# A change to a kernel

A Trainium2 kernel in raw Bass. Each change is traced through the code before it is run; then its result is given, and at the end why.

## The inputs

From the reference program:

~~~python
kernel_name = 'mk_seq_postln_d1_jaxref_r8_cdbf9e'
_drawn_inputs = setup_inputs
def setup_inputs(seed: int=0):
    np.random.seed(seed)
    _w = jnp.asarray
    def _L0_attn_setup():
        import jax, jax.numpy as jnp
        import numpy as np
        N_HEADS = 16
        HEAD_DIM = 64
        DIM = 128
        BATCH = 2
        SEQ = 256
        key = jax.random.key(seed)
        ks = jax.random.split(key, 6)
        hd = N_HEADS * HEAD_DIM
        scale_in = 1.0 / np.sqrt(DIM)
        scale_out = 1.0 / np.sqrt(hd)
        return {'x': jax.random.normal(ks[0], (BATCH, SEQ, DIM), dtype=jnp.float32), 'Wq': jax.random.normal(ks[1], (DIM, hd), dtype=jnp.float32) * scale_in, 'Wk': jax.random.normal(ks[2], (DIM, hd), dtype=jnp.float32) * scale_in, 'Wv': jax.random.normal(ks[3], (DIM, hd), dtype=jnp.float32) * scale_in, 'Wo': jax.random.normal(ks[4], (hd, DIM), dtype=jnp.float32) * scale_out, 'bo': jnp.zeros((DIM,), dtype=jnp.float32)}
    _L0_attn_in = _L0_attn_setup()
    def _L0_ffn_setup():
        import jax, jax.numpy as jnp
        import numpy as np
        TOP_K = 2
        key = jax.random.key(seed)
        k1, k2, k3, k4 = jax.random.split(key, 4)
        B, S, H, F, E = (2, 256, 128, 352, 8)
        hidden_states = jax.random.normal(k1, (B, S, H), dtype=jnp.float32)
        wqkv = jax.random.normal(k2, (3 * E, H), dtype=jnp.float32) * 0.02
        w1 = jax.random.normal(k3, (E, 2 * F, H), dtype=jnp.float32) * 0.02
        w2 = jax.random.normal(k4, (E, H, F), dtype=jnp.float32) * 0.02
        return {'hidden_states': hidden_states, 'wqkv': wqkv, 'w1': w1, 'w2': w2}
    _L0_ffn_in = _L0_ffn_setup()
    _d = {'L0_attn_x': _L0_attn_in['x'], 'L0_attn_Wq': _L0_attn_in['Wq'], 'L0_attn_Wk': _L0_attn_in['Wk'], 'L0_attn_Wv': _L0_attn_in['Wv'], 'L0_attn_Wo': _L0_attn_in['Wo'], 'L0_attn_bo': _L0_attn_in['bo'], 'L0_ffn_wqkv': _L0_ffn_in['wqkv'], 'L0_ffn_w1': _L0_ffn_in['w1'], 'L0_ffn_w2': _L0_ffn_in['w2']}
    _x0 = _d['L0_attn_x']
    _d['L0_attn_x'] = jax.random.normal(jax.random.fold_in(jax.random.key(seed), 1), (2, 1024, 128), dtype=_x0.dtype)
    del _x0
    return _d
def setup_inputs(seed=0):
    import zlib
    import numpy as np
    out = dict(_drawn_inputs(seed))
    spreads = {'L0_attn_bo': (0.0, 0.1)}
    factors = {'L0_ffn_wqkv': 8.0, 'L0_ffn_w1': 8.0, 'L0_ffn_w2': 8.0}
    for name, (base, spread) in spreads.items():
        noise = np.random.default_rng([zlib.crc32(name.encode()), seed]).standard_normal(out[name].shape)
        drawn = base * np.exp(spread * noise) if base else spread * noise
        out[name] = jnp.asarray(drawn.astype(out[name].dtype))
    for name, factor in factors.items():
        out[name] = (out[name] * factor).astype(out[name].dtype)
    return out
~~~

## The kernel

This version passes the check below. Parts that the changes do not touch are left out, as marked.

~~~python
from contextlib import ExitStack
import concourse.bass as bass
from concourse import mybir
ALU = mybir.AluOpType
ACT = mybir.ActivationFunctionType
AX = mybir.AxisListType
F32 = mybir.dt.float32
F32R = mybir.dt.float32r
F16 = mybir.dt.float16
I32 = mybir.dt.int32
P = 128
B, S, D = 2, 1024, 128
H, HD = 16, 64
E, F = 8, 352
T = B * S // P
TB = S // P
PAIRS = B * H // 2
VW = 2 * HD + 1
EPS = 1e-5
SCALE = HD ** -0.5
EXP_BIAS = 4.0
V_TOP = 32768.0
QK_TOP = 4096.0
XW_TOP = 16384.0
MAX_UNIT = 32768.0
QK_UNIT = QK_TOP / (D * XW_TOP * XW_TOP)
V_UNIT = V_TOP / (D * XW_TOP * XW_TOP)
CH = 8
PCH = 2 * CH
HALF = PAIRS // 2
LEAD_S = 3
LEAD_M = 14
PRO_MISC = 9
PRO_V = T
assert LEAD_M + 2 == PRO_V
JOBS = {0: ("values", 0), 1: ("maxima", 1), 2: ("project", 0), 4: ("project", 1), 6: ("project", 2), 8: ("project", 3),
        10: ("maxima", 0), 11: ("turn", 0), 12: ("add", 0), 13: ("turn", 1), 14: ("add", 1), 15: ("values", 1)}
FRONT_JOBS = {(9, 15): ("turnx", 0), (10, 9): ("turnx", 1), (10, 15): ("mix", 0), (11, 0): ("mix", 1), (13, 0): ("rank", 0)}
FRONT_WORK = (("vector", 9, 0, "statistics", 0), ("vector", 9, 0, "statistics", 1), ("vector", 9, 1, "statistics", 2),
              ("vector", 9, 2, "spread", 0), ("vector", 9, 2, "spread", 1),
              ("pool", 9, 5, "widen", 0), ("vector", 9, 6, "halve", 0),
              ("pool", 9, 9, "root", 0), ("pool", 9, 9, "root", 1), ("pool", 9, 10, "root", 2), ("pool", 9, 11, "root", 3),
              ("scalar", 9, 12, "apply", 0), ("scalar", 9, 14, "apply", 1), ("scalar", 10, 1, "apply", 2), ("scalar", 10, 4, "apply", 3),
              ("scalar", 10, 7, "rows", 0), ("scalar", 10, 10, "rows", 1), ("scalar", 10, 13, "rows", 2), ("scalar", 11, 1, "rows", 3),
              ("pool", 11, 5, "multiply", 0), ("vector", 11, 7, "top", 0), ("pool", 11, 11, "subtract", 0),
              ("vector", 11, 11, "sums", 0), ("vector", 11, 12, "invert", 0), ("pool", 11, 13, "values", 0),
              ("vector", 11, 15, "sums", 1), ("pool", 12, 3, "ratio", 0), ("vector", 12, 2, "best", 0),
              ("pool", 12, 6, "margin", 0), ("pool", 12, 6, "match", 0), ("vector", 12, 6, "first", 0),
              ("pool", 12, 10, "match", 1), ("vector", 12, 9, "second", 0), ("pool", 12, 13, "match", 2),
              ("vector", 12, 12, "first", 1), ("pool", 13, 0, "match", 3), ("pool", 13, 0, "count", 0),
              ("pool", 13, 1, "share", 0), ("vector", 13, 2, "total", 0), ("pool", 13, 5, "share", 1),
              ("vector", 13, 5, "weight", 0), ("pool", 13, 6, "over", 0), ("vector", 13, 6, "tally", 0),
              ("pool", 13, 9, "summed", 0), ("vector", 13, 8, "tally", 1), ("pool", 13, 12, "place", 0),
              ("vector", 13, 11, "where", 0), ("pool", 13, 15, "where", 1), ("pool", 15, 9, "passed", 0),
              ("vector", 15, 10, "owner", 0), ("pool", 15, 14, "owner", 1))
SEND_AT = {divmod(PCH * 14 + (8 * n) // 3, PCH): n for n in range(12)}
LATE_WORK = {0: (("values", 0),), 1: (("sums", 1), ("ratio", 0), ("best", 0), ("margin", 0)),
             2: (("match", 0), ("first", 0), ("match", 1)), 3: (("second", 0), ("match", 2), ("first", 1)),
             4: (("match", 3), ("count", 0)), 5: (("share", 0), ("total", 0)), 6: (("share", 1), ("weight", 0)),
             7: (("over", 0), ("tally", 0), ("summed", 0)), 8: (("tally", 1), ("place", 0)),
             9: (("where", 0), ("where", 1)), 10: (("passed", 0), ("owner", 0), ("owner", 1))}
LATE_RANK = 6
LATE_LOGITS = 3
LATE_SEND = 8
FRONT_SCALAR = {(11, 10): "products", (12, 5): "logits"}
PIECES = ((0, 3), (3, 6), (6, 8))
PAD = 4
NBB = T + E - 1
ROW = D + 2
NOWHERE = 1 << 20
F_CHUNKS = [(0, 128), (128, 128), (256, 96)]
def jobs_of(pp):
    def has(kind, k):
        if kind == "project":
            return pp + 2 < PAIRS
        if kind == "maxima":
            return k == 1 or pp + 1 < PAIRS
        if kind == "values":
            return pp < HALF
        return pp > 0
    own = {slot: job for slot, job in JOBS.items() if has(*job)}
    own.update({slot: job for (pair, slot), job in FRONT_JOBS.items() if pair == pp})
    left = [(slot, *own[slot]) for slot in sorted(own)]
    return {slot: (kind, k, number) for number, (slot, kind, k) in enumerate(left)}
def first_job(pp):
    return PRO_MISC + sum(len(jobs_of(i)) for i in range(pp))
def front_job(kind, k):
    for (pair, slot), job in FRONT_JOBS.items():
        if job == (kind, k):
            return first_job(pair) + jobs_of(pair)[slot][2]
def projected(pp):
    return first_job(pp) + 1 + max(number for kind, _, number in jobs_of(pp).values() if kind == "project")
def spreads(a, pairs):
    return 96 * pairs - (64 if a == 0 else 0)
def value_tile(j):
    batch, j = divmod(j, 2 * TB)
    h, i = divmod(j, TB)
    return batch * TB + i, h
class Front:
    def __init__(self, nc, ctx, y, v):
        sb = lambda name, shape, dt: ctx.enter_context(nc.sbuf_tensor(name, shape, dt))
        sem = lambda name: ctx.enter_context(nc.semaphore(name))
        self.y = y
        first_values = v
        end = 4 * E * F
        self.w1 = first_values[:, 0:end].bitcast(F32).rearrange("p (e f) -> p e f", e=E)
        self.x1T = first_values[:, end:end + 2 * S].bitcast(F32)
        end += 2 * S
        self.prod = first_values[:, end:end + 2 * TB * E * E].bitcast(F32).rearrange("p (t e f) -> p t e f", e=E, f=E)
        end += 2 * TB * E * E
        self.pv = first_values[:, end:end + 2 * TB * E * E].bitcast(F32).rearrange("p (t e f) -> p t e f", e=E, f=E)
        self.stats = sb("stats", [P, T, 6], F32)
        self.mv = sb("mv", [P, T, 2], F32)
        self.rstd = sb("rstd", [P, T], F32)
        self.square = sb("square", [P, T], F32)
        self.shift = sb("shift", [P, T], F32)
        self.wg = sb("wg", [P, 3 * E], F32)
        self.mixed = sb("mixed", [P, TB, 3 * E], F32)
        self.g = sb("g", [P, 8, TB, E], F32)
        self.one = sb("one", [P, 5, TB], F32)
        self.rank = sb("rank", [P, E], F32)
        self.hot = sb("hot", [P, 2, TB, E], F32)
        self.chosen = sb("chosen", [P, PAD + TB, E], F32)
        self.cum = sb("cum", [P, 2, PAD + TB, E], F32)
        self.before = sb("before", [P, P], F32)
        self.ones = sb("ones", [P, P], F32)
        self.steps128 = sb("steps128", [P, TB], F32)
        self.block_no = sb("block_no", [P, NBB], F32)
        self.below = sb("below", [P, E, E], F32)
        self.ranked = sb("ranked", [P, TB * E + E], F32)
        self.over = sb("over", [P, E, TB], F32)
        self.tally = sb("tally", [P, 3, E], F32)
        self.summed = sb("summed", [P, E, E], F32)
        self.place = sb("place", [P, TB, E], F32)
        self.picked = sb("picked", [P, 2, TB, E], F32)
        self.where = sb("where", [P, 2, TB], F32)
        self.where_i = sb("where_i", [P, B, 2, TB], I32)
        self.passed = sb("passed", [1, NBB, E], F32)
        self.owner = sb("owner", [1, NBB], F32)
        self.owner_i = sb("owner_i", [1, B * NBB], I32)
        self.rows = [sb("rows0", [P, 2, TB, ROW], F32)]
        self.s_wg, self.s_w1, self.s_const, self.s_gexp = sem("s_wg"), sem("s_w1"), sem("s_const"), sem("s_gexp")
        self.s_chain = {"vector": sem("s_vector_chain"), "pool": sem("s_pool_chain")}
        self.s_part = [{"vector": sem("s_vector_part"), "pool": sem("s_pool_part"), "scalar": sem("s_scalar_part")},
                       {"vector": sem("s_late_part")}]
        self.s_sent = [sem("s_sent0"), sem("s_sent1")]
        self.steps = {"vector": 0, "pool": 0}
    def then(self, engine, name, ins):
        self.steps[name] += 1
        ins.then_inc(self.s_chain[name], 1)
        engine.wait_ge(self.s_chain[name], self.steps[name])
    def number(self, kind, k):
        return [work[3:] for work in FRONT_WORK].index((kind, k))
    def parts_before(self, b, name, number):
        if b == 1:
            return number - self.number("multiply", 0)
        return sum(work[0] == name for work in FRONT_WORK[:number])
    def wait_before(self, engine, b, number):
        for name, done in self.s_part[b].items():
            before = self.parts_before(b, name, number)
            if before:
                engine.wait_ge(done, before)
    def wait_part(self, engine, b, kind, k):
        number = self.number(kind, k)
        name = FRONT_WORK[number][0] if b == 0 else "vector"
        engine.wait_ge(self.s_part[b][name], self.parts_before(b, name, number + 1))
FRONT_CONSTANTS = 9
def front_constant(nc, pool, f, k):
    if k == 0:
        nc.gpsimd.memset(f.ones[:], 1.0).then_inc(f.s_const, 1)
    if k == 1:
        pool.wait_ge(f.s_const, 1)
        nc.gpsimd.affine_select(out=f.before[:], in_=f.ones[:], compare_op=ALU.is_gt, fill=0.0, base=0,
                                pattern=[[1, P]], channel_multiplier=-1).then_inc(f.s_const, 1)
    if k == 2:
        nc.gpsimd.memset(f.below[:], 1.0).then_inc(f.s_const, 1)
    if k == 3:
        pool.wait_ge(f.s_const, 3)
        nc.gpsimd.affine_select(out=f.below[:], in_=f.below[:], compare_op=ALU.is_gt, fill=0.0, base=0,
                                pattern=[[1, E], [-1, E]], channel_multiplier=0).then_inc(f.s_const, 1)
    if k == 4:
        nc.gpsimd.iota(f.steps128[:], pattern=[[P, TB]], base=0, channel_multiplier=0,
                       allow_small_or_imprecise_dtypes=True).then_inc(f.s_const, 1)
    if k == 5:
        nc.gpsimd.iota(f.block_no[:], pattern=[[1, NBB]], base=0, channel_multiplier=0,
                       allow_small_or_imprecise_dtypes=True).then_inc(f.s_const, 1)
    if k == 6:
        nc.gpsimd.iota(f.rank[:], pattern=[[-1, E]], base=E, channel_multiplier=0,
                       allow_small_or_imprecise_dtypes=True).then_inc(f.s_const, 1)
    if k == 7:
        nc.gpsimd.memset(f.chosen[:, 0:PAD, :], 0.0).then_inc(f.s_const, 1)
    if k == 8:
        nc.gpsimd.memset(f.cum[:, :, 0:PAD, :], 0.0).then_inc(f.s_const, 1)
def row_ids(nc, f, b, done):
    for k in range(2):
        nc.gpsimd.iota(f.rows[b][:, k, :, D:D + 1].rearrange("p t c -> p (t c)").bitcast(I32), pattern=[[2 * P, TB]],
                       base=2 * S * b + k, channel_multiplier=2).then_inc(done, 1)
HALF_ONE = 0x5F3759DF
REFINED = 3
def root_of(nc, unit, then, f, tiles, step):
    variance, root, square = f.mv[:, tiles, 1], f.rstd[:, tiles], f.square[:, tiles]
    if step == 0:
        return unit.tensor_scalar(root.bitcast(I32), square.bitcast(I32), -1.0, float(HALF_ONE), ALU.mult, ALU.add)
    then(unit.tensor_tensor(square, root, root, ALU.mult))
    then(unit.tensor_tensor(square, square, variance, ALU.mult))
    then(unit.tensor_scalar(square, square, -0.5, 1.5, ALU.mult, ALU.add))
    return unit.tensor_tensor(root, root, square, ALU.mult)
def halve_of(nc, f, tiles):
    return nc.vector.tensor_scalar(f.square[:, tiles].bitcast(I32), f.mv[:].bitcast(I32)[:, tiles, 1], 1, None,
                                   ALU.logical_shift_right)
def shift_of(nc, unit, then, f, tiles):
    then(unit.tensor_tensor(f.shift[:, tiles], f.mv[:, tiles, 0], f.rstd[:, tiles], ALU.mult))
    return unit.tensor_scalar(f.shift[:, tiles], f.shift[:, tiles], -1.0, None, ALU.mult)
def statistics_of(nc, f, tiles):
    for t in tiles:
        ins = nc.vector.bn_stats(f.stats[:, t, :], f.y[:, t, :])
    return ins
def spread_of(nc, f, tiles):
    for t in tiles:
        ins = nc.vector.bn_aggr(f.mv[:, t, :], f.stats[:, t, :])
    return ins
def front_part(nc, engine, name, f, b, kind, k):
    unit = nc.gpsimd if name == "pool" else nc.vector
    then = lambda ins: f.then(engine, name, ins)
    tiles = slice(b * TB, (b + 1) * TB)
    full = [P, TB, E, E]
    across = lambda x: x.unsqueeze(3).broadcast_to(full)
    along = lambda x: x.unsqueeze(2).broadcast_to(full)
    each = lambda x: x.unsqueeze(2).broadcast_to([P, x.shape[1], E])
    both = lambda x: x.unsqueeze(1).broadcast_to([P, 2, TB, E])
    ranks = f.rank[:].unsqueeze(1).broadcast_to([P, TB, E])
    g, one, hot, prod = f.g, f.one, f.hot, f.prod
    def compared(out, left, right, op):
        if name == "vector":
            return unit.tensor_tensor(out, left, right, op)
        then(unit.tensor_tensor(out, left, right, ALU.subtract))
        return unit.tensor_scalar(out, out, 0.0, None, op)
    f.wait_before(engine, b, f.number(kind, k))
    if kind == "statistics":
        last = statistics_of(nc, f, range(b * TB + PIECES[k][0], b * TB + PIECES[k][1]))
    if kind == "spread":
        last = spread_of(nc, f, range(b * TB + 4 * k, b * TB + 4 * k + 4))
    if kind == "widen":
        last = unit.tensor_scalar(f.mv[:, tiles, 1], f.mv[:, tiles, 1], EPS, None, ALU.add)
    if kind == "halve":
        last = halve_of(nc, f, tiles)
    if kind == "root":
        last = root_of(nc, unit, then, f, tiles, k)
        if k == REFINED:
            then(last)
            last = shift_of(nc, unit, then, f, tiles)
    if kind == "apply":
        for t in range(b * TB + 2 * k, b * TB + 2 * k + 2):
            if name == "scalar":
                last = nc.scalar.activation(f.y[:, t, :], f.y[:, t, :], ACT.Identity, bias=f.shift[:, t:t + 1],
                                            scale=f.rstd[:, t:t + 1])
                continue
            last = unit.tensor_scalar(f.y[:, t, :], f.y[:, t, :], f.rstd[:, t:t + 1], f.shift[:, t:t + 1],
                                      ALU.mult, ALU.add)
    if kind == "rows":
        slot, half = divmod(k, 2)
        src = f.y[:, b * TB + 4 * half:b * TB + 4 * half + 4, :]
        dst = f.rows[b][:, slot, 4 * half:4 * half + 4, 0:D]
        last = nc.scalar.copy(dst, src) if name == "scalar" else unit.tensor_copy(dst, src)
    if kind == "multiply":
        last = unit.tensor_tensor(prod, across(f.mixed[:, :, 0:E]), along(f.mixed[:, :, E:2 * E]), ALU.mult)
    if kind == "top":
        last = unit.tensor_reduce(g[:, 0], prod, AX.X, ALU.max)
    if kind == "subtract":
        last = unit.tensor_tensor(prod, prod, across(g[:, 0]), ALU.subtract)
    if kind == "values":
# ... lines 272 to 318 left out
    if kind == "weight":
        last = unit.tensor_reduce(f.rows[b][:, :, :, D + 1], f.picked[:], AX.X, ALU.add)
    if kind == "over":
        totals = f.ranked[:, TB * E:TB * E + E]
# ... lines 323 to 346 left out
def front_at(nc, engine, name, f, pp, s):
    for on, pair, step, kind, k in FRONT_WORK:
        if (on, pair, step) == (name, pp, s):
            front_part(nc, engine, name, f, 0, kind, k)
def send_row(nc, f, io, b, n):
    t, slot = divmod(n, 2)
    nc.gpsimd.indirect_dma_start(
        io["sorted"][:, :], bass.IndirectOffsetOnAxis(f.where_i[:, b, slot, t:t + 1], 0),
        f.rows[b][:, slot, t, :], None).then_inc(f.s_sent[b], 16)
def front_mix(nc, f, out, tiles):
    for i in tiles:
        mm = nc.tensor.matmul(out[:, i * 3 * E:(i + 1) * 3 * E], f.x1T[:, i * P:(i + 1) * P], f.wg[:], start=True, stop=True)
    return mm
def front_rank(nc, f, out):
    nc.tensor.matmul(out[:, 0:TB * E], f.before[:], f.chosen[:, PAD:, :].rearrange("p t e -> p (t e)"),
                     start=True, stop=False)
    nc.tensor.matmul(out[:, 0:TB * E], f.ones[:], f.cum[:, 0, PAD - 1:PAD + TB - 1, :].rearrange("p t e -> p (t e)"),
                     start=False, stop=True)
    return nc.tensor.matmul(out[:, TB * E:TB * E + E], f.ones[:], f.cum[:, 0, PAD + TB - 1, :], start=True, stop=True)
def front_exp(nc, act, f, b, kind):
    f.wait_part(act, b, "subtract" if kind == "products" else "margin", 0)
    part = f.prod if kind == "products" else f.g[:, 4]
    nc.scalar.activation(part, part, ACT.Exp).then_inc(f.s_gexp, 1)
def attention(nc, io, mem):
    f = mem["front"]
    with ExitStack() as ctx:
        sb = lambda name, shape, dt: ctx.enter_context(nc.sbuf_tensor(name, shape, dt))
        sem = lambda name: ctx.enter_context(nc.semaphore(name))
# ... lines 375 to 402 left out
        sps = ctx.enter_context(nc.psum_tensor("sps", [P, 2, 1024], F32))
        mps = ctx.enter_context(nc.psum_tensor("mps", [P, 1024], F32))
        pair_bank = ctx.enter_context(nc.psum_tensor("pair_bank", [P, 2, 512], F32))
        ops, misc = pair_bank[:, 0, :], pair_bank[:, 1, :]
        early_mps = [mps[:], pair_bank[:].rearrange("p n c -> p (n c)")]
        O = ops[:, 0:4 * (HD + 1)].rearrange("p (q c) -> p q c", c=HD + 1)
# ... lines 409 to 434 left out
        def _(sp):
            def spread_head(par, a, hi=hi, lo=lo):
                r = slice(HD * a, HD * a + HD)
                for dst, src in ((q_hh[0:HD, par, a, :], hi[r, 0, :]), (q_hh[HD:P, par, a, :], hi[r, 0, :]),
                                 (q_lm[0:HD, par, a, :], lo[r, 0, :]), (k_hl[0:HD, par, a, :], hi[r, 1, :]),
                                 (k_hl[HD:P, par, a, :], lo[r, 1, :]), (k_h1[0:HD, par, a, :], hi[r, 1, :])):
                    sp.dma_start(dst, src).then_inc(s_head[a], 16)
# ... lines 442 to 459 left out
            for pp in range(PAIRS):
# ... lines 461 to 472 left out
                if pp == 1:
                    sp.wait_ge(s_pad, 2)
                    sp.dma_start(io["sorted"].rearrange("(n p) c -> p n c", p=P),
                                 mem["pad"][:].unsqueeze(1).broadcast_to([P, B * NBB, ROW])).then_inc(mem["s_padded"], 16)
                if pp in (9, 10, 11, 12):
                    sp.wait_ge(s_pv, PCH * HALF)
# ... lines 479 to 521 left out
            def three_products(out, a, b):
                a_hi, a_lo = a
                b_hi, b_lo = b
                nc.tensor.matmul(out, a_hi, b_hi, start=True, stop=False)
                nc.tensor.matmul(out, a_hi, b_lo, start=False, stop=False)
                return nc.tensor.matmul(out, a_lo, b_hi, start=False, stop=True)
            def values_of(j, out):
                t, h = value_tile(j)
                x, w = slice(t * P, (t + 1) * P), slice(h * 512, (h + 1) * 512)
                return three_products(out, (xT_hi[:, x], xT_lo[:, x]), (w_hi[:, 2, w], w_lo[:, 2, w]))
            def early_values(j):
                if j >= 4:
                    pe.wait_ge(s_v32, j - 3)
                else:
                    pe.wait_ge(s_used, 5 + j)
                values_of(j, sps[:, j // 2 % 2, j % 2 * 512:(j % 2 + 1) * 512]).then_inc(s_vps, 1)
            def project(pp, k, out):
                batch, it = divmod(pp, HALF)
                x = slice(batch * S + k % 2 * 512, batch * S + k % 2 * 512 + 512)
                w = slice(it * P, (it + 1) * P)
                return three_products(out, (w_hi[:, k // 2, w], w_lo[:, k // 2, w]), (xT_hi[:, x], xT_lo[:, x]))
            def turn_maxima(a, job, items):
                pe.wait_ge(s_mx, items)
                pe.wait_ge(s_used, job)
                nc.tensor.transpose(misc[0:TB, 0:P], mx[:, a, :], mem["ident"][:]).then_inc(s_misc, 1)
            def turn_output(par, half, job, units):
                pe.wait_ge(s_oevac, units)
                pe.wait_ge(s_used, job)
                for q in range(4):
                    mm = nc.tensor.transpose(misc[:, q * P:(q + 1) * P], mem["ao"][:, par, 4 * half + q, :],
                                             mem["ident"][:])
                mm.then_inc(s_misc, 1)
            def turn_tokens(half, job):
                f.wait_part(pe, 0, "apply", 2 * half + 1)
                pe.wait_ge(s_used, job)
                for q in range(4):
                    mm = nc.tensor.transpose(misc[:, q * P:(q + 1) * P], mem["y"][:, 4 * half + q, :], mem["ident"][:])
                mm.then_inc(s_misc, 1)
            def project_output(par, job, loads):
                pe.wait_ge(s_wo, loads)
                pe.wait_ge(s_used, job)
                for q in range(4):
                    mm = nc.tensor.matmul(misc[:, q * P:(q + 1) * P], aoT[:, q, :], mem["wo"][:, par, :],
                                          start=True, stop=True)
                mm.then_inc(s_misc, 1)
# ... lines 567 to 659 left out
        def _(act):
            def exps(n):
                act.wait_ge(s_scores, n + 1)
                nc.scalar.activation(p32[:, n % 4, :], sps[:, n % 2, :], ACT.Exp, bias=EXP_BIAS, scale=escale[:, 0:1])
                nc.scalar.activation(ph[:, n % 4, :], sps[:, n % 2, :], ACT.Exp, bias=EXP_BIAS,
                                     scale=escale[:, 0:1]).then_inc(s_exp, 1)
            def send_max(par, a, jobs, sent):
                act.wait_ge(s_used, jobs)
                if sent:
                    act.wait_ge(s_negm, sent)
                act.dma_start(q_lm[HD:HD + 1, par, a, :], negm[:, a, :]).then_inc(s_negm, 16)
            def round_piece(k, job, pairs, src=misc[:], hi=hi):
                if pairs and k == 0:
                    for a in range(2):
                        act.wait_ge(s_head[a], spreads(a, pairs))
                act.wait_ge(s_misc, job + 1)
                nc.scalar.activation(hi[:, k // 2, k % 2 * 512:(k % 2 + 1) * 512], src, ACT.Copy,
                                     scale=QK_UNIT).then_inc(s_hi, 1)
            def take_turned(job):
                act.wait_ge(s_misc, job + 1)
                nc.scalar.activation(aoT[:].rearrange("p q t -> p (q t)"), misc[:], ACT.Copy,
                                     scale=vinv[:, 0:1]).then_inc(s_used, 1)
            def value_rows(j):
                t, h = value_tile(j)
                return v[:, t, h * H // 2:(h + 1) * H // 2, 0:HD]
            def early_high_values(j):
                act.wait_ge(s_vps, j + 1)
                if j >= 4:
                    act.wait_ge(s_vlo, j - 3)
                src = sps[:, j // 2 % 2, j % 2 * 512:(j % 2 + 1) * 512]
                nc.scalar.activation(value_rows(j), src.rearrange("p (h c) -> p h c", c=HD), ACT.Copy,
                                     scale=V_UNIT).then_inc(s_vhi, 1)
                nc.scalar.activation(v32[:, j % 4, :], src, ACT.Copy, scale=V_UNIT).then_inc(s_v32, 1)
            def high_values(j, job):
                act.wait_ge(s_misc, job + 1)
                nc.scalar.activation(value_rows(j), misc[:].rearrange("p (h c) -> p h c", c=HD), ACT.Copy,
                                     scale=V_UNIT).then_inc(s_vhi, 1)
            def high_weights(k):
                nc.scalar.activation(w_hi[:, k, :], w_raw[k], ACT.Copy, scale=scales[:, k + 1:k + 2]).then_inc(s_whi, 1)
# ... lines 699 to 717 left out
            act.wait_ge(s_xlo, 2)
            act.wait_ge(s_scaled, 2)
            for n in range(LEAD_S):
                if n == 2:
                    act.wait_ge(s_vlo, PRO_V)
                exps(n)
            value = PRO_V
            for pp in range(PAIRS):
                par = pp % 2
                jobs, job = jobs_of(pp), first_job(pp)
                for s in range(PCH):
                    kind, k, number = jobs.get(s - 1, (None, 0, 0))
                    if kind == "maxima":
                        send_max(par if k else 1 - par, k, job + number + 1, 32 * pp + (16 if k else 32))
                    if PCH * pp + s + LEAD_S < PAIRS * PCH:
                        exps(PCH * pp + s + LEAD_S)
                    kind, k, number = jobs.get(s, (None, 0, 0))
                    if kind == "project":
                        round_piece(k, job + number, pp + 2)
                    if kind == "turn":
                        take_turned(job + number)
                    if kind == "values":
                        high_values(value, job + number)
                        value += 1
                    front_at(nc, act, "scalar", f, pp, s)
                    if (pp, s) in FRONT_SCALAR:
                        front_exp(nc, act, f, 0, FRONT_SCALAR[pp, s])
            act.wait_ge(s_negm, 16 * 2 * PAIRS)
        @block.gpsimd
        def _(pool):
            def low_parts(n):
                pool.wait_ge(s_exp, n + 1)
                nc.gpsimd.tensor_tensor(pl[:, n % 4, :], p32[:, n % 4, :], ph[:, n % 4, :],
                                        ALU.subtract).then_inc(s_subp, 1)
            nc.gpsimd.memset(mem["ident"][:], 0.0).then_inc(s_zero, 1)
            pool.wait_ge(s_zero, 1)
            nc.gpsimd.affine_select(out=mem["ident"][:], in_=mem["ident"][:], compare_op=ALU.not_equal, fill=1.0,
                                    base=0, pattern=[[-1, P]], channel_multiplier=1).then_inc(s_ident, 1)
            nc.gpsimd.memset(mem["pad"][:], 0.0).then_inc(s_pad, 1)
            pool.wait_ge(s_pad, 1)
            nc.gpsimd.memset(mem["pad"][:, D:D + 1].bitcast(I32), NOWHERE).then_inc(s_pad, 1)
            pool.wait_ge(s_pad, 2)
            nc.gpsimd.memset(k_h1[HD:HD + 1], MAX_UNIT).then_inc(s_init, 1)
            pool.wait_ge(s_init, 1)
            for k in range(FRONT_CONSTANTS):
                front_constant(nc, pool, f, k)
            row_ids(nc, f, 0, mem["s_ids"])
            def early_low_values(j):
                t, h = value_tile(j)
                rows = v[:, t, h * H // 2:(h + 1) * H // 2, :]
                pool.wait_ge(s_v32, j + 1)
                nc.gpsimd.tensor_tensor(rows[:, :, HD + 1:VW], v32[:, j % 4, :].rearrange("p (h c) -> p h c", c=HD),
                                        rows[:, :, 0:HD], ALU.subtract).then_inc(s_vlo, 1)
            pool.wait_ge(s_bound, 2)
            pool.wait_ge(s_w[2], 16)
            nc.gpsimd.tensor_scalar(w32[:], w_raw[2], scales[:, 3:4], None, ALU.mult).then_inc(s_wv32, 1)
            pool.wait_ge(s_whi, 3)
            pool.wait_ge(s_wv32, 1)
            nc.gpsimd.tensor_tensor(w_lo[:, 2, :], w32[:], w_hi[:, 2, :], ALU.subtract).then_inc(s_wvlo, 1)
            pool.wait_ge(s_x, 16)
            pool.wait_ge(s_bo, 16)
            nc.gpsimd.tensor_tensor(mem["y"][:], mem["y"][:], bo[:].unsqueeze(1).broadcast_to([P, T, D]),
                                    ALU.add).then_inc(s_xbo, 1)
            for j in range(PRO_V):
                early_low_values(j)
            for pp in range(PAIRS):
                for s in range(PCH):
                    low_parts(PCH * pp + s)
                    if (pp, s) == (11, 5):
                        pool.wait_ge(s_used, front_job("mix", 1) + 1)
                    if (pp, s) == (13, 6):
                        pool.wait_ge(s_used, front_job("rank", 0) + 1)
                    front_at(nc, pool, "pool", f, pp, s)
                    if (pp, s) in SEND_AT:
                        if SEND_AT[pp, s] == 0:
                            pool.wait_ge(mem["s_padded"], 16)
                            pool.wait_ge(mem["s_ids"], 2)
                            f.wait_part(pool, 0, "rows", 3)
                            f.wait_part(pool, 0, "weight", 0)
                            f.wait_part(pool, 0, "where", 1)
                        send_row(nc, f, io, 0, SEND_AT[pp, s])
        @block.vector
        def _(dve):
            def reduce_max(item):
                pp, i = divmod(item, PCH)
                dve.wait_ge(s_maxmm, item + 1)
                src = early_mps[item % 2] if item < LEAD_M else mps[:]
                nc.vector.tensor_reduce(mx[:, i // TB, i % TB:i % TB + 1], src, AX.X, ALU.max).then_inc(s_mx, 1)
            def low_values(j):
                t, h = value_tile(j)
                rows = v[:, t, h * H // 2:(h + 1) * H // 2, :]
                dve.wait_ge(s_vhi, j + 1)
                nc.vector.scalar_tensor_tensor(
                    out=rows[:, :, HD + 1:VW], in0=misc[:].rearrange("p (h c) -> p h c", c=HD), scalar=V_UNIT,
                    in1=rows[:, :, 0:HD], op0=ALU.mult, op1=ALU.subtract)\
                    .then_inc(s_used, 1)
            def rest_of_piece(k, pieces, src=misc[:], hi=hi, lo=lo):
                dve.wait_ge(s_hi, pieces)
                cols = slice(k % 2 * 512, (k % 2 + 1) * 512)
                nc.vector.scalar_tensor_tensor(out=lo[:, k // 2, cols], in0=src, scalar=QK_UNIT,
                                               in1=hi[:, k // 2, cols], op0=ALU.mult,
                                               op1=ALU.subtract).then_inc(s_used, 1)
            def negate_maxima(a, job, sent):
                if sent is not None:
                    dve.wait_ge(s_negm, sent)
                dve.wait_ge(s_misc, job + 1)
                nc.vector.tensor_scalar(negm[:, a, :], misc[0:TB, 0:P], -1.0 / MAX_UNIT, None,
                                        ALU.mult).then_inc(s_used, 1)
            def add_output(pp, half, job):
                dve.wait_ge(s_misc, job + 1)
                tiles = slice(pp // HALF * TB + 4 * half, pp // HALF * TB + 4 * half + 4)
                y = mem["y"][:, tiles, :]
                nc.vector.tensor_tensor(y, misc[:].rearrange("p (q d) -> p q d", q=4), y, ALU.add).then_inc(s_used, 1)
            def normalise(par, a, half, unit):
                dve.wait_ge(s_pv, 4 * unit + 4)
                nc.vector.reciprocal(rec[:], O[:, :, HD]).then_inc(s_rec, 1)
                dve.wait_ge(s_rec, unit + 1)
                nc.vector.tensor_tensor(mem["ao"][:, par, 4 * half:4 * half + 4, a * HD:(a + 1) * HD], O[:, :, 0:HD],
                                        rec[:].unsqueeze(2).broadcast_to([P, 4, HD]),
                                        ALU.mult).then_inc(s_oevac, 1)
            def take_front(kind, half, job):
                dve.wait_ge(s_misc, job + 1)
                if kind == "turnx":
                    nc.vector.tensor_copy(f.x1T[:, 512 * half:512 * half + 512], misc[:]).then_inc(s_used, 1)
                if kind == "mix":
                    nc.vector.tensor_copy(f.mixed[:, 4 * half:4 * half + 4, :].rearrange("p t c -> p (t c)"),
                                          misc[:, half * 12 * E:(half + 1) * 12 * E]).then_inc(s_used, 1)
                if kind == "rank":
                    nc.vector.tensor_copy(f.ranked[:], misc[:, 0:TB * E + E]).then_inc(s_used, 1)
                dve.wait_ge(s_used, job + 1)
            def low_inputs(batch):
                x = slice(batch * S, (batch + 1) * S)
                dve.wait_ge(s_xhi, batch + 1)
                nc.vector.scalar_tensor_tensor(out=xT_lo[:, x], in0=xT[:, x], scalar=scales[:, 0:1], in1=xT_hi[:, x],
                                               op0=ALU.mult, op1=ALU.subtract).then_inc(s_xlo, 1)
            def low_weights(k):
                dve.wait_ge(s_whi, k + 1)
                nc.vector.scalar_tensor_tensor(out=w_lo[:, k, :], in0=w_raw[k], scalar=scales[:, k + 1:k + 2],
                                               in1=w_hi[:, k, :], op0=ALU.mult, op1=ALU.subtract).then_inc(s_wlo, 1)
            nc.vector.memset(v[:, :, :, HD:HD + 1].rearrange("p t h o -> p (t h) o"), 1.0).then_inc(s_ones, 1)
            for column, loaded, part in ((1, s_w[0], w_raw[0]), (0, s_xT, xT), (2, s_w[1], w_raw[1]), (3, s_w[2], w_raw[2])):
                dve.wait_ge(loaded, 16)
                nc.vector.tensor_reduce(tops[:, column:column + 1], part, AX.X, ALU.max,
                                        apply_absolute_value=True).then_inc(s_top, 1)
            nc.vector.memset(ones4[:], 1.0).then_inc(s_four, 1)
            dve.wait_ge(s_ones, 1)
            dve.wait_ge(s_topT, 1)
            nc.vector.tensor_reduce(highest[:], misc[0:4, 0:P], AX.X, ALU.max).then_inc(s_high, 1)
            dve.wait_ge(s_high, 1)
            dve.wait_ge(s_ident, 1)
            nc.vector.tensor_scalar(spread_tops[:], mem["ident"][0:4, 0:4], highest[:, 0:1], None,
                                    ALU.mult).then_inc(s_high, 1)
            dve.wait_ge(s_alltop, 1)
# ... lines 871 to 928 left out
def mixture(nc, io, mem):
    f = mem["front"]
    YB = 16
    FINAL = NBB + 8
    PARTS = 8 + REFINED
    with ExitStack() as ctx:
        sb = lambda name, shape, dt: ctx.enter_context(nc.sbuf_tensor(name, shape, dt))
        sem = lambda name: ctx.enter_context(nc.semaphore(name))
        y = mem["y"]
        f.rows.append(sb("rows1", [P, 2, TB, ROW], F32))
        aoT = sb("aoT2", [P, 2, 512], F32)
        w1 = f.w1
# ... lines 941 to 943 left out
        w2 = sb("w2", [P, E, 3, D], F32)
        xb = sb("xb", [P, NBB, ROW], F32)
        x_hi = sb("x_hi", [P, 2, P], F32R)
        x_lo = sb("x_lo", [P, 2, P], F32R)
# ... lines 948 to 952 left out
        bank = ctx.enter_context(nc.psum_tensor("bank", [P, 8, 512], F32))
# ... lines 954 to 961 left out
        s_turn, s_taken, s_mixmm, s_mixed = sem("s_turn"), sem("s_taken"), sem("s_mixmm"), sem("s_mixed")
        s_rank, s_ranked, s_ids = sem("s_rank"), sem("s_ranked"), sem("s_ids1")
        s_spread, s_root, s_shifted, s_rows1 = sem("s_spread"), sem("s_root"), sem("s_shifted"), sem("s_rows1")
        s_normed = [sem("s_normed_act"), sem("s_normed_dve")]
# ... lines 966 to 981 left out
            def fetch_block(i):
                sp.dma_start(xb[:, i % NBB, :], io["sorted"][i * P:(i + 1) * P, :]).then_inc(s_xb[i % NBB], 16)
            def fetch_home(k):
                sp.dma_start(back[:, 4 * k:4 * k + 4], io["home"][4 * k * 2 * P:(4 * k + 4) * 2 * P, :].rearrange(
                    "(t p s) d -> p t s d", p=P, s=2)).then_inc(s_back[k], 16)
            out = io["out"].rearrange("b (t p) d -> p (b t) d", p=P)
            def store(k):
                sp.wait_ge(s_final, min(4 * k + 4, T - 2))
                if k == 3:
                    sp.wait_ge(s_final_dve, 1)
                sp.dma_start(out[:, 4 * k:4 * k + 4, :], y[:, 4 * k:4 * k + 4, :]).then_inc(s_out, 16)
# ... lines 993 to 1033 left out
            def turn_block(i):
                pe.wait_ge(s_xb[i % NBB], 16 * (i // NBB) + 16)
                if i >= 2:
                    pe.wait_ge(s_xlo, i - 1)
                nc.tensor.transpose(x_of(i), xb[:, i % NBB, 0:D], mem["ident"][:]).then_inc(s_xt, 1)
            def hidden(i, owner_of):
                pe.wait_ge(s_xlo, i + 1)
                if i >= 2:
                    pe.wait_ge(s_he, i - 1)
                for out, o in ((a_of(i), 0), (g_of(i), F)):
                    w_hi = w1_hi[:, bass.ds(owner_of, 1), o:o + F].rearrange("p e f -> p (e f)")
                    w_lo = w1_lo[:, bass.ds(owner_of, 1), o:o + F].rearrange("p e f -> p (e f)")
                    nc.tensor.matmul(out, x_hi[:, i % 2, :], w_hi, start=True, stop=False)
                    nc.tensor.matmul(out, x_hi[:, i % 2, :], w_lo, start=False, stop=False)
                    mm = nc.tensor.matmul(out, x_lo[:, i % 2, :], w_hi, start=False, stop=True)
                mm.then_inc(s_h, 1)
            def turn_hidden(i):
                pe.wait_ge(s_he, i + 1)
                if i >= 1:
                    pe.wait_ge(s_heT, i)
                for c, (off, n) in enumerate(F_CHUNKS):
                    tr = nc.tensor.transpose(heT_bank[0:n, c * P:(c + 1) * P], he[:, i % 2, off:off + n], mem["ident"][:])
                tr.then_inc(s_het, 1)
# ... lines 1057 to 1090 left out
        def _(act):
            def high_weights(e):
                nc.scalar.copy(w1_hi[:, e, :], w1[:, e, :]).then_inc(s_whi, 1)
# ... lines 1094 to 1100 left out
                high_weights(e)
            act.wait_ge(s_spread, 1)
            nc.scalar.activation(f.rstd[:, TB:], f.mv[:, TB:, 1], ACT.Sqrt, bias=EPS).then_inc(s_root, 1)
            act.wait_ge(s_shifted, 1)
            for t in range(TB, TB + 4):
                ins = nc.scalar.activation(y[:, t, :], y[:, t, :], ACT.Identity, bias=f.shift[:, t:t + 1],
                                           scale=f.rstd[:, t:t + 1])
            ins.then_inc(s_normed[0], 1)
            for half in range(2):
                act.wait_ge(s_turn, half + 1)
                nc.scalar.copy(f.x1T[:, half * 512:(half + 1) * 512], tps[:, half, :]).then_inc(s_taken, 1)
            act.wait_ge(s_mixmm, 1)
            nc.scalar.copy(f.mixed[:].rearrange("p t c -> p (t c)"), mps).then_inc(s_mixed, 1)
            front_exp(nc, act, f, 1, "products")
            def take_block(i):
                act.wait_ge(s_xt, i + 1)
                if i >= 2:
                    act.wait_ge(s_h, i - 1)
                nc.scalar.copy(x_hi[:, i % 2, :], x_of(i)).then_inc(s_xhi, 1)
            def silus(i):
                act.wait_ge(s_h, i + 1)
                if i >= 2:
                    act.wait_ge(s_he, i - 1)
                nc.scalar.activation(silu[:, i % 2, :], a_of(i), ACT.Silu).then_inc(s_silu, 1)
            def take_hidden(i):
                act.wait_ge(s_het, i + 1)
                if i >= 2:
                    act.wait_ge(s_ymm, i - 1)
                nc.scalar.copy(heT[:, i % 2, 0:2 * P], heT_bank[:, 0:2 * P])
                nc.scalar.copy(heT[0:F - 2 * P, i % 2, 2 * P:], heT_bank[0:F - 2 * P, 2 * P:]).then_inc(s_heT, 1)
            def weigh(i):
                act.wait_ge(s_ymm, i + 1)
                if i >= YB:
                    act.wait_ge(s_gone[(i - YB) % NBB], 16 * ((i - YB) // NBB + 1))
                nc.scalar.activation(yb[:, i % YB, :], y_bank, ACT.Copy,
                                     scale=xb[:, i % NBB, D + 1:D + 2]).then_inc(s_yb, 1)
            def apply_norm(t):
                act.wait_ge(s_ready, 1)
                nc.scalar.activation(y[:, t, :], y[:, t, :], ACT.Identity, bias=f.shift[:, t:t + 1],
                                     scale=f.rstd[:, t:t + 1]).then_inc(s_final, 1)
            take_block(0)
            take_block(1)
            for i in range(B * NBB + 2):
                if i < B * NBB:
                    silus(i)
                if i + 2 < B * NBB:
                    take_block(i + 2)
                if 1 <= i < B * NBB + 1:
                    take_hidden(i - 1)
                if i >= 2:
                    weigh(i - 2)
                if i == LATE_LOGITS:
                    front_exp(nc, act, f, 1, "logits")
                if FINAL + PARTS <= i < FINAL + PARTS + TB // 2:
                    apply_norm(2 * (i - FINAL - PARTS))
                    apply_norm(2 * (i - FINAL - PARTS) + 1)
            for k in (2, 3):
                act.wait_ge(s_spread, k)
                nc.scalar.activation(f.rstd[:, 4 * k:4 * k + 4], f.mv[:, 4 * k:4 * k + 4, 1], ACT.Sqrt,
                                     bias=EPS).then_inc(s_root, 1)
            for k in (2, 3):
                act.wait_ge(s_shifted, k)
                for t in range(4 * k, 4 * k + (4 if k == 2 else 2)):
                    nc.scalar.activation(y[:, t, :], y[:, t, :], ACT.Identity, bias=f.shift[:, t:t + 1],
                                         scale=f.rstd[:, t:t + 1]).then_inc(s_final, 1)
        @block.gpsimd
        def _(pool):
            for n in range(len(SEND_AT), 2 * TB):
                send_row(nc, f, io, 0, n)
            row_ids(nc, f, 1, s_ids)
            for slot in range(2):
                for half in range(2):
                    pool.wait_ge(s_normed[half], 1)
                    nc.gpsimd.tensor_copy(f.rows[1][:, slot, 4 * half:4 * half + 4, 0:D],
                                          y[:, TB + 4 * half:TB + 4 * half + 4, :]).then_inc(s_rows1, 1)
            def send_rows():
                pool.wait_ge(s_ids, 2)
                pool.wait_ge(s_rows1, 4)
                f.wait_part(pool, 1, "weight", 0)
                f.wait_part(pool, 1, "where", 1)
                for n in range(2 * TB):
                    send_row(nc, f, io, 1, n)
            for i in range(B * NBB):
                if i == LATE_SEND:
                    send_rows()
                pool.wait_ge(s_yb, i + 1)
                nc.gpsimd.indirect_dma_start(
                    io["home"][:, :], bass.IndirectOffsetOnAxis(xb[:, i % NBB, D:D + 1].bitcast(I32), 0),
                    yb[:, i % YB, :], None, bounds_check=2 * T * P - 1, oob_is_err=False).then_inc(s_gone[i % NBB], 16)
        @block.vector
        def _(dve):
            def add_output(half):
                tiles = slice(TB + 4 * half, TB + 4 * half + 4)
                dve.wait_ge(s_wout, half + 1)
                f.then(dve, "vector", nc.vector.tensor_tensor(y[:, tiles, :], bank[:, 3 + half, :].rearrange(
                    "p (q d) -> p q d", q=4), y[:, tiles, :], ALU.add))
            def low_weights(e):
                dve.wait_ge(s_whi, e + 1)
                nc.vector.tensor_tensor(w1_lo[:, e, :], w1[:, e, :], w1_hi[:, e, :], ALU.subtract).then_inc(s_wlo, 1)
            then = lambda ins: f.then(dve, "vector", ins)
            part = lambda kind, k=0: front_part(nc, dve, "vector", f, 1, kind, k)
            def factors(tiles, n):
                dve.wait_ge(s_root, n)
                then(nc.vector.reciprocal(f.rstd[:, tiles], f.rstd[:, tiles]))
                then(nc.vector.scalar_tensor_tensor(out=f.shift[:, tiles], in0=f.mv[:, tiles, 0], scalar=-1.0,
                                                    in1=f.rstd[:, tiles], op0=ALU.mult, op1=ALU.mult))
            def apply_here(tiles):
                for t in tiles:
                    ins = nc.vector.tensor_scalar(y[:, t, :], y[:, t, :], f.rstd[:, t:t + 1], f.shift[:, t:t + 1],
                                                  ALU.mult, ALU.add)
                return ins
            low_weights(0)
            add_output(0)
            then(statistics_of(nc, f, range(TB, TB + 4)))
            add_output(1)
            then(statistics_of(nc, f, range(TB + 4, T)))
            spread_of(nc, f, range(TB, T)).then_inc(s_spread, 1)
            low_weights(1)
            factors(slice(TB, T), 1)
            nc.vector.tensor_copy(f.square[:, 0:1], f.shift[:, TB:TB + 1]).then_inc(s_shifted, 1)
            apply_here(range(TB + 4, T)).then_inc(s_normed[1], 1)
            for e in range(2, E):
                low_weights(e)
            dve.wait_ge(s_mixed, 1)
            part("multiply")
            part("top")
            part("subtract")
            def take_ranks():
                dve.wait_ge(s_rank, 1)
                nc.vector.tensor_copy(f.ranked[:], rank_bank).then_inc(s_ranked, 1)
                dve.wait_ge(s_ranked, 1)
            def split_block(i):
                dve.wait_ge(s_xhi, i + 1)
                nc.vector.tensor_tensor(x_lo[:, i % 2, :], x_of(i), x_hi[:, i % 2, :], ALU.subtract).then_inc(s_xlo, 1)
            def gated(i):
                dve.wait_ge(s_silu, i + 1)
                if i >= 2:
                    dve.wait_ge(s_het, i - 1)
                nc.vector.tensor_tensor(he[:, i % 2, :], silu[:, i % 2, :], g_of(i), ALU.mult).then_inc(s_he, 1)
            def final_part(b, step):
                if step < 4:
                    k, slot = 2 * b + step // 2, step % 2
                    group = slice(4 * k, 4 * k + 4)
                    dve.wait_ge(s_back[k], 16)
                    f.then(dve, "vector", nc.vector.tensor_tensor(y[:, group, :], y[:, group, :], back[:, group, slot, :], ALU.add))
                if step in (4, 5):
                    k = 2 * b + step - 4
                    then(statistics_of(nc, f, range(4 * k, 4 * k + 4)))
                if step == 6:
                    then(spread_of(nc, f, range(b * TB, (b + 1) * TB)))
                if step >= 7:
                    if step == 7:
                        then(nc.vector.tensor_scalar(f.mv[:, b * TB:(b + 1) * TB, 1], f.mv[:, b * TB:(b + 1) * TB, 1],
# ... lines 1254 to 1283 left out
def bass_transformer_layer_moe(nc, x, xT, Wq, Wk, Wv, Wo, bo, wqkvT, w1T, w2T, out):
    io = dict(x=x, xT=xT, Wq=Wq, Wk=Wk, Wv=Wv, Wo=Wo, bo=bo, wqkvT=wqkvT, w1T=w1T, w2T=w2T, out=out)
    io["sorted"] = nc.dram_tensor("sorted", [B * NBB * P, ROW], F32, kind="Internal").ap()
    io["home"] = nc.dram_tensor("home", [2 * T * P, D], F32, kind="Internal").ap()
    with ExitStack() as ctx:
        sb = lambda name, shape, dt: ctx.enter_context(nc.sbuf_tensor(name, shape, dt))
        mem = {
            "pad": sb("pad", [P, ROW], F32),
            "s_padded": ctx.enter_context(nc.semaphore("s_padded")),
            "ident": sb("ident", [P, P], F32),
# ... lines 1294 to 1298 left out
            "s_ids": ctx.enter_context(nc.semaphore("s_ids")),
# ... lines 1300 to 1304 left out
def kernel(L0_attn_x, L0_attn_Wq, L0_attn_Wk, L0_attn_Wv, L0_attn_Wo, L0_attn_bo, L0_ffn_wqkv, L0_ffn_w1, L0_ffn_w2):
# ... lines 1306 to 1319 left out
    for name, a in ins.items():
        a = np.ascontiguousarray(a)
        arrays[f"in_{name}"] = a
        args.append(nc.dram_tensor(f"in_{name}", a.shape, mybir.dt.from_np(a.dtype), kind="ExternalInput").ap())
    args.append(nc.dram_tensor("out_0", (B, S, D), F32, kind="ExternalOutput").ap())
# ... lines 1325 to 1328 left out
~~~

## The check

Each version is built for the chip and then run in the instruction-level simulator with its race detector on. The run must end, and the outputs must be finite and agree with the reference within bounds. A version can fail by a data race, a semaphore race, a deadlock, NaN or inf, wrong values, a read of memory that it has not written, or a refusal by the build. The simulator fills memory that was never written with NaN and refuses most reads of bytes that still belong to an earlier tile.

## Change 1, to the kernel above

~~~diff
--- before.py
+++ after.py
@@ -66,7 +66,7 @@
 PIECES = ((0, 3), (3, 6), (6, 8))
 PAD = 4
 NBB = T + E - 1
-ROW = D + 2
+ROW = D + 16
 NOWHERE = 1 << 20
 F_CHUNKS = [(0, 128), (128, 128), (256, 96)]
 def jobs_of(pp):
@@ -192,6 +192,7 @@
     if k == 8:
         nc.gpsimd.memset(f.cum[:, :, 0:PAD, :], 0.0).then_inc(f.s_const, 1)
 def row_ids(nc, f, b, done):
+    nc.gpsimd.memset(f.rows[b][:, :, :, D + 2:ROW].rearrange("p k t c -> p (k t) c"), 0.0).then_inc(done, 1)
     for k in range(2):
         nc.gpsimd.iota(f.rows[b][:, k, :, D:D + 1].rearrange("p t c -> p (t c)").bitcast(I32), pattern=[[2 * P, TB]],
                        base=2 * S * b + k, channel_multiplier=2).then_inc(done, 1)
@@ -791,7 +792,7 @@
                     if (pp, s) in SEND_AT:
                         if SEND_AT[pp, s] == 0:
                             pool.wait_ge(mem["s_padded"], 16)
-                            pool.wait_ge(mem["s_ids"], 2)
+                            pool.wait_ge(mem["s_ids"], 3)
                             f.wait_part(pool, 0, "rows", 3)
                             f.wait_part(pool, 0, "weight", 0)
                             f.wait_part(pool, 0, "where", 1)
@@ -1174,7 +1175,7 @@
                     nc.gpsimd.tensor_copy(f.rows[1][:, slot, 4 * half:4 * half + 4, 0:D],
                                           y[:, TB + 4 * half:TB + 4 * half + 4, :]).then_inc(s_rows1, 1)
             def send_rows():
-                pool.wait_ge(s_ids, 2)
+                pool.wait_ge(s_ids, 3)
                 pool.wait_ge(s_rows1, 4)
                 f.wait_part(pool, 1, "weight", 0)
                 f.wait_part(pool, 1, "where", 1)
~~~

### Trace

1. The hunks in order.
   - `ROW = D + 2` becomes `D + 16`, so 130 becomes 144. It touches `pad`, `sorted`, `rows0`, `rows1` and `xb`.
   - `row_ids` gains a Pool memset of columns 130 to 143 of `f.rows[b]`, with one increment on `done`.
   - The wait before the first send on `mem["s_ids"]` goes from 2 to 3.
   - The wait on the mixture's `s_ids` in `send_rows` goes from 2 to 3.

2. Does any user of `ROW` keep the old width? The DRAM tensor is `[B * NBB * P, ROW]`, which is 46*128 = 5888 rows of 144. The fill views it as `"(n p) c -> p n c"`, giving [128, 46, 144]. Its source, `mem["pad"][:].unsqueeze(1).broadcast_to([P, B * NBB, ROW])`, has the same shape. `send_row` sends `f.rows[b][:, slot, t, :]`, 144 elements, into rows of 144. `fetch_block` fills `xb[:, i % NBB, :]`, 144, from a [128, 144] slice. All printed widths follow the constant.

3. Who writes the new columns before they are read? In `pad`, `nc.gpsimd.memset(mem["pad"][:], 0.0)` covers all 144, then column 128 gets `NOWHERE`. The SP fill waits `s_pad` at 2, so both writes are complete. In `rows[b]`, columns 0 to 127 come from the `rows` parts or the mixture's `tensor_copy`, 128 from the iotas, 129 from `weight`, and 130 to 143 from the new memset. No column is left unwritten.

4. Is the memset operand legal? The slice is [128, 2, 8, 14] with steps 1152, 144 and 1. Merging k and t works because 8*144 = 1152, giving [128, 16, 14] with steps 144 and 1. It is fp32 in SBUF on Pool, starting at element 130, byte 520, a multiple of 4. Partitions remain dim 0. Legal.

5. Can the memset collide with its Pool neighbours? The following iotas write `D:D + 1`, column 128 only, for k = 0 and 1. The memset writes bytes 520 to 575 of each 576-byte row, the iota bytes 512 to 515, and `weight` bytes 516 to 519. Scalar copies write bytes 0 to 511. These are disjoint, so missing waits between them expose nothing. In attention the preceding instructions are the front constants in other tensors. In mixture they are sends from `rows[0]`, which only read `rows0`, while the memset writes `rows1`.

6. Do the counts still close? Batch 0: `row_ids(nc, f, 0, mem["s_ids"])` runs once, giving 1 + 1 + 1 = 3. The send with n = 0 sits at pair 14, step 0, since `divmod(16 * 14, 16)` is (14, 0), and waits 3. By itself, a wait of 2 would leave one of three writes uncovered; 3 demands all. Sends n = 1 to 11 follow that wait on Pool, the last at 224 + 29 = 253, or (15, 13). Sends 12 to 15 come from mixture, later in the same Pool program. Batch 1: the local `s_ids` also reaches 3, and `send_rows` waits 3 at i = 8 before its 16 sends. Both waits are reachable and no printed wait retains 2.

7. Could a wait be met by foreign increments? `mem["s_ids"]` ("s_ids") and the local one ("s_ids1") are distinct semaphores, each incremented only in its `row_ids` call as printed. A value of 3 needs every increment, so no subset can satisfy it.

8. Is the fill of `sorted` still ordered before the scatter? `pool.wait_ge(mem["s_padded"], 16)` stands before n = 0. The DMA page of the Trainium skill says the full 16 means all data has landed; one DMA increments it, so the larger fill is still covered. Its runs grow from 520 to 576 bytes, one per row: 5888 spread over 16 engines, far from 65,535 each.

9. Do consumers in the mixture shift? `turn_block` reads `xb[..., 0:D]`, `weigh` reads `D + 1:D + 2`, and the home scatter reads `D:D + 1` as I32. All index from `D`. Slot reuse at i = 23 depends on `NBB`, which is unchanged. The zero columns reach no arithmetic.

10. Space: `pad` grows 56 bytes, `rows0` and `rows1` 896 each, and `xb` 23*14*4 = 1288. That is 952 bytes in attention and 3136 in mixture. Several allocations in both functions are left out, so no total can be formed; this remains the residual doubt.

11. Weighing: neither an ordering fault nor an uncovered byte appears. The riskiest new access is the scatter reading columns 130 to 143 of `rows`, closed by `pool.wait_ge(mem["s_ids"], 3)` and `pool.wait_ge(s_ids, 3)`. A build refusal for SBUF space is the only alternative with weight. The forecast is that the version passes, with values unchanged.

Verdict before the run: it passes the check (chance of passing: 86 in 100).

### Result

The version passed the check. It also gave the right result on a Trainium2 chip.

## Why change 1 passed

A near version read memory that it had not written, or went out of bounds:

~~~text
RuntimeError: Attempt to read data for sbuf tensor rows0 (id: 42) accessed memory that's partially uninitialized
~~~

From that version to this one:

~~~diff
--- before.py
+++ after.py
@@ -193,4 +193,5 @@
         nc.gpsimd.memset(f.cum[:, :, 0:PAD, :], 0.0).then_inc(f.s_const, 1)
 def row_ids(nc, f, b, done):
+    nc.gpsimd.memset(f.rows[b][:, :, :, D + 2:ROW].rearrange("p k t c -> p (k t) c"), 0.0).then_inc(done, 1)
     for k in range(2):
         nc.gpsimd.iota(f.rows[b][:, k, :, D:D + 1].rearrange("p t c -> p (t c)").bitcast(I32), pattern=[[2 * P, TB]],
@@ -792,5 +793,5 @@
                         if SEND_AT[pp, s] == 0:
                             pool.wait_ge(mem["s_padded"], 16)
-                            pool.wait_ge(mem["s_ids"], 2)
+                            pool.wait_ge(mem["s_ids"], 3)
                             f.wait_part(pool, 0, "rows", 3)
                             f.wait_part(pool, 0, "weight", 0)
@@ -1175,5 +1176,5 @@
                                           y[:, TB + 4 * half:TB + 4 * half + 4, :]).then_inc(s_rows1, 1)
             def send_rows():
-                pool.wait_ge(s_ids, 2)
+                pool.wait_ge(s_ids, 3)
                 pool.wait_ge(s_rows1, 4)
                 f.wait_part(pool, 1, "weight", 0)
~~~

The widened row is the risk. `send_row` sends all of `f.rows[b][:, slot, t, :]`, now 144 floats. The older writers cover only columns 0 to 127 (`rows`, or the mixture's `tensor_copy`), 128 (the iotas) and 129 (`weight`). Columns 130 to 143 are written only by the new memset over `D + 2:ROW`.

The near version already had `ROW = D + 16` but not this memset. Its message, a read of `rows0` that is "partially uninitialized", fits those 14 columns. The reader is likely the first `send_row` of batch 0; the message does not name the instruction. The check gives the deciding rule: a read of memory that was not written fails, and `send_row` reads every byte of its row.

Order matters as well as coverage. `row_ids` now makes three increments, and both waits ask for 3, `pool.wait_ge(mem["s_ids"], 3)` and `pool.wait_ge(s_ids, 3)`, so the memset and both iotas are complete before any send. The Trainium skill's GPSIMD page says consecutive Pool instructions are no barrier between cores, and that completion gates what waits on the semaphore. The new memset with the old waits of 2 was not run. The memset and the iotas write disjoint columns, so they need no order between themselves.

The trace in hindsight. The forecast was right. Step 3 decided it by listing a writer for each column of `rows[b]`, and step 6 added the order by counting 1 + 1 + 1 = 3 against both waits. Recounted: the merge step 8*144 = 1152, the last early send 224 + 29 = 253 at (15, 13), 5888 rows in `sorted`, and growth of 952 and 3136 bytes all hold. Step 10 left SBUF space open because allocations are left out; the build and the run settle that it fits. Step 9 rested on printed readers only, with parts of the mixture left out. The correct result on the chip shows no harm from the wider rows in that run.

To carry over. When a row that a DMA sends whole is widened, list the writer of every added column in each source buffer, and, where the new writer increments the semaphore waited on and no other wait before the send covers these writes, raise the wait before the send by the number of increments the new writer adds.
